# A change to a kernel

A Trainium2 kernel in raw Bass. Each change is traced through the code before it is run; then its result is given, and at the end why.

## The inputs

From the reference program:

~~~python
kernel_name = 'mk_adj_preln_d4_adj_r2_cad9c5'
~~~

The reference program's inputs, by name, type and shape:

~~~text
x: float32 [16, 512, 128]
adj: float32 [512, 512]
L0_gnn_W1: float32 [128, 128]
L0_gnn_b1: float32 [128]
L0_gnn_W2: float32 [128, 128]
L0_gnn_b2: float32 [128]
L1_gnn_Wg0: float32 [128, 128]
L1_gnn_bg0: float32 [128]
L1_gnn_Wg1: float32 [128, 128]
L1_gnn_bg1: float32 [128]
L1_gnn_Wih: float32 [4, 512, 128]
L1_gnn_Whh: float32 [4, 512, 128]
L1_gnn_bih: float32 [4, 512]
L1_gnn_bhh: float32 [4, 512]
L2_gnn_W1: float32 [256, 128]
L2_gnn_b1: float32 [256]
L2_gnn_g1: float32 [256]
L2_gnn_be1: float32 [256]
L2_gnn_W2: float32 [128, 256]
L2_gnn_b2: float32 [128]
L2_gnn_g2: float32 [128]
L2_gnn_be2: float32 [128]
L3_gnn_Wqkv: float32 [128, 384]
L3_gnn_Wo: float32 [128, 128]
~~~

## The kernel

This version passes the check below. Parts that the changes do not touch are left out, as marked.

~~~python
from contextlib import ExitStack, contextmanager
import concourse.bass as bass
from concourse import mybir
F32=mybir.dt.float32
BF16=mybir.dt.bfloat16
ALU=mybir.AluOpType
ACT=mybir.ActivationFunctionType
AX=mybir.AxisListType
P=128
N=512
NT=N//P
class Steps:
    def __init__(self, sem, base=0):
        self.sem, self.base, self.n = sem, base, 0
# ... lines 15 to 21 left out
def constants(nc, sem, ident, ones, below, sub):
    filled=sem("filled"); shaped=sem("shaped")
    with nc.Block() as block:
        @block.gpsimd
        def _(pool):
            for b in (ident,ones,below,sub):
# ... lines 28 to 33 left out
def laplacian(nc, sem, psum, ident, adj_dram, adj, adjT, deg, L):
    with ExitStack() as c:
        sb1=lambda n,s: c.enter_context(nc.sbuf_tensor(n,s,F32))
# ... lines 37 to 39 left out
        with nc.Block() as block:
# ... lines 41 to 63 left out
            def _(v):
# ... lines 65 to 80 left out
                link(nc.vector.reciprocal(st[:,5,:],st[:,4,:]))
# ... lines 82 to 84 left out
                link(nc.vector.reciprocal(st[:,6,:],st[:,5,:]))
# ... lines 86 to 141 left out
    if regime(m)==3: return (NT,0)
    if m>=2*P+PANEL: return (1,copies_of(2*P//PANEL))
    if p<0: return (NT-1,0)
    b=panel_block(p)
    return (NT-1,copies_of(p)) if b+m%PANEL-update_from(p)<NT-1 else (b,copies_of(p)+1)
def tridiagonalise(nc, sem, psum, ident, ones, below, sub, A0, A1_, V, tau, esub):
    with ExitStack() as c:
        sb1=lambda n,s: c.enter_context(nc.sbuf_tensor(n,s,F32))
        SLOTS=2*PANEL; Y_,C_,E_,X_,Z_,PC_,D_,G_=range(8); CW=G_+2*SLOTS; ROW0=64
        XG=sb1("vectors",[P,NT,CW]); prod=sb1("pair_products",[P,NT,2*SLOTS]); gp=sb1("norm_and_pair_parts",[P,2+2*SLOTS]); cprod=sb1("correction_products",[P,2,NT,2*SLOTS]); cor=sb1("correction",[P,2,NT])
        sq=sb1("small_products",[P,3,NT]); dp=sb1("dot_parts",[P,2]); px=sb1("A_x_col",[P,NT]); xm=sb1("x_below",[P,NT]); ym=sb1("y_below",[P,NT]); xq=sb1("x_by_shift",[P,NT]); xt=sb1("x_scaled",[P,NT]); yq=sb1("y_scaled",[P,NT]); ubh=sb1("half_bu",[P,NT]); sh=sb1("signed_unit",[P,1])
        junk=sb1("products",[P,NT,N]); s=sb1("refl",[P,2,10]); tiny=sb1("tiny",[P,1]); dsub=sb1("delta_sub",[P,NT,N])
        still=c.enter_context(nc.sbuf_tensor("zero_stream",[P,N],BF16))
        turned=sb1("pairs_and_turned",[P,NT,32+SLOTS])
        gta=sb1("pairs_rows",[P,N]); gtb=sb1("pairs_rows_neg",[P,N])
        x_ready=sem("x_ready"); turned_ready=sem("pairs_turned_ready"); nrm_ready=sem("norm_part_ready"); gp_ready=sem("pair_parts_ready"); h_ready=sem("sign_ready"); sh_ready=sem("signed_unit_ready"); xm_ready=sem("x_below_ready"); u_ready=sem("beta_ready"); y_ready=sem("y_ready"); c_ready=sem("A_col_ready"); dp_ready=sem("dot_parts_ready"); kap_ready=sem("kappa_ready"); pc_ready=sem("p_col_ready"); w_ready=sem("w_ready"); ds=sem("dve_step"); e_ready=sem("unit_col_ready")
        xrow_ps=sem("xrow_ps"); s2_ps=sem("s2_ps"); sel_ps=sem("rows_ps"); g_ps=sem("pair_dots_ps"); Ax_ps=sem("Ax_ps"); r_ready=sem("inverse_norm_ready"); dot_ps=sem("u_dots_ps"); master=sem("A_in_psum"); gt_ps=sem("pairs_rows_ps"); up_ps=sem("A_updated_ps"); rest_ps=sem("rest_ps")
        root=sem("root"); t2_ready=sem("twice_norm_ready"); ub_ready=sem("bu_ready"); ubh_ready=sem("half_bu_ready"); kept=sem("refl_kept"); gt_copied=sem("pairs_rows_copied"); A_copied=sem("A_copied"); squares=sem("rest_squares")
        MA=psum[0:4]; XR,GT=psum[4:6]
        LAST=N-1; PANELS=N//PANEL; TAIL=(NT-1)*P
        NORM=psum[6]; ROWS=psum[7][:,ROW0-2:ROW0+2+2*SLOTS]
        swapped=lambda a: a.rearrange("p (s e) -> p s e",e=2)[:,:,::-1]
        in_pairs=lambda a: a.rearrange("p (s e) -> p s e",e=2)
        def pair_dots(m): return psum[(7,7,4,1)[regime(m)]][:,0:2+2*SLOTS]
# ... lines 166 to 172 stand in the diff
            @block.tensor
            def _(pe):
                pe.wait_ge(x_ready,1)
                for t in range(NT):
                    nc.tensor.matmul(MA[t][:],ident[:],A0[:,t,:],start=True,stop=True).then_inc(master,1)
                def streamed(m, count):
                    t,copies=still_tile(m)
                    if count and copies: pe.wait_ge(A_copied,copies)
                    for _ in range(count):
                        nc.tensor.matmul(psum[t][:],still[:,0:P],still[:],start=False,stop=True,skip_group_check=True)
                def transposed(p):
                    pe.wait_ge(turned_ready,p+1)
# ... lines 185 to 187 left out
                    ins.then_inc(gt_ps,1)
                def updated(p, t):
# ... lines 190 to 192 left out
                    nc.tensor.matmul(MA[t][:,c0:N],gta[:,t*P:(t+1)*P],gtb[:,c0:N],start=False,stop=True,skip_group_check=True).then_inc(up_ps,1)
                def pivot(m): return ident[:,m%P:m%P+1].broadcast_to([P,P])
                def row_selected(m, t):
                    n=4+2*pending(m)[1] if pending(m) else 4
                    lo=PC_-X_ if m>=TAIL else 0
                    nc.tensor.matmul(in_pairs(ROWS[:,lo:n]),pivot(m),swapped(XG[:,t,X_+lo:X_+n]),start=True,stop=True).then_inc(sel_ps,1)
                def product(m, j, rows=None):
                    b=m//P; o=(j-pe_tiles(m)[0])*WIDE
                    pe.wait_ge(A_copied,copies_of(version(m)))
                    if PANEL<m<P+PANEL: pe.wait_ge(gt_copied,2*((m-1)//PANEL))
                    for t in range(NT-1,b-1,-1) if rows is None else rows:
                        ins=nc.tensor.matmul(ax(m)[:,o:o+WIDE],A[version(m)%2][:,t,j*P:(j+1)*P],XG[:,t,X_:X_+1].broadcast_to([P,WIDE]),start=t==NT-1,stop=t==b)
                    if j==pe_tiles(m)[0] and t==b: ins.then_inc(Ax_ps,1)
                def norm(m):
                    pe.wait_ge(nrm_ready,m)
                    if m>1: pe.wait_ge(kap_ready,m-1)
                    nc.tensor.matmul(norm2(m),ones[:],gp[:,0:1],start=True,stop=True).then_inc(s2_ps,1)
# ... lines 210 to 217 stand in the diff
                        ins=nc.tensor.matmul(in_pairs(pair_dots(m)[:,2+2*L[0]:2+2*L[1]]),XG[:,t,X_:X_+1].broadcast_to([P,P]),swapped(XG[:,t,G_+2*L[0]:G_+2*L[1]]),start=t==b,stop=t==NT-1)
                    ins.then_inc(g_ps,1)
                for m in range(1,N):
                    b=m//P; L=pending(m); tiles=pe_tiles(m); r=regime(m)
                    pe.wait_ge(x_ready,m)
                    if r<3:
                        if r==2: product(m,NT-1)
                        else:
# ... lines 226 to 237 stand in the diff
                        if ends_panel(m): transposed(m//PANEL-1)
                        if update_tile(m): updated(*update_tile(m))
                        streamed(m,streams(m)[0])
                        if r<2:
                            pe.wait_ge(dp_ready,m)
                            nc.tensor.matmul(dots(m),ones[:],dp[:],start=True,stop=True).then_inc(dot_ps,1)
                        else:
                            pe.wait_ge(y_ready,m)
                            for t in range(b,NT):
                                ins=nc.tensor.matmul(dots(m),V[:,t,m-1:m].broadcast_to([P,P]),XG[:,t,Y_:Y_+2],start=t==b,stop=t==NT-1)
                            ins.then_inc(dot_ps,1)
                    else:
                        pe.wait_ge(e_ready,m-TAIL+1)
                        if m==TAIL: pe.wait_ge(kap_ready,m-1)
                        nc.tensor.matmul(NORM[:,0:2],XG[:,NT-1,X_:X_+1].broadcast_to([P,P]),XG[:,NT-1,E_:X_+1],start=True,stop=True).then_inc(s2_ps,1)
# ... lines 253 to 255 left out
                        product(m,NT-1)
# ... lines 257 to 260 left out
                        nc.tensor.matmul(dots(m),V[:,NT-1,m-1:m].broadcast_to([P,P]),XG[:,NT-1,Y_:Y_+2],start=True,stop=True).then_inc(dot_ps,1)
                    if TAIL<=m+1<N:
# ... lines 263 to 269 left out
                for t in range(NT):
                    pe.wait_ge(squares,t+1)
                    ins=nc.tensor.matmul(XR[:],ones[:],dsub[:,t,:],start=t==0,stop=t==NT-1)
                ins.then_inc(rest_ps,1)
            @block.scalar
            def _(act):
                def pairs_turned(p):
# ... lines 277 to 279 left out
                    nc.scalar.activation(turned[:,sl,32:32+SLOTS].rearrange("p t (s e) -> p t s e",e=2),XG[:,sl,lo:lo+SLOTS].rearrange("p t (s e) -> p t s e",e=2)[:,:,:,::-1],ACT.Copy,scale=-1.0).then_inc(turned_ready,1)
                def rows_copied(p):
                    c0=panel_block(p)*P
                    act.wait_ge(gt_ps,p+1)
                    nc.scalar.copy(gta[0:SLOTS,c0:N],GT[0:SLOTS,c0:N]).then_inc(gt_copied,1)
                    nc.scalar.copy(gtb[0:SLOTS,c0:N],GT[32:32+SLOTS,c0:N]).then_inc(gt_copied,1)
                def tile_copied(p, t):
                    c0=PANEL*(p-p%2)
                    act.wait_ge(up_ps,copies_of(p)+(t-panel_block(p)+1))
                    nc.scalar.copy(A[(p+1)%2][:,t,c0:N],MA[t][:,c0:N]).then_inc(A_copied,1)
                def reflector_kept(q):
                    nc.scalar.copy(tau[:,q-1:q],s[:,q%2,T0:T0+1]).then_inc(kept,1)
                    nc.scalar.copy(esub[:,q-1:q],s[:,q%2,S_:S_+1]).then_inc(kept,1)
                for m in range(1,N):
                    i=m-1; b=m//P; sl=slice(b,NT); u=m%2; U_=G_+2*slot(m); wide=b<NT-1; r=regime(m)
# ... lines 295 to 301 stand in the diff
                    if wide: ins=nc.scalar.copy(xm[:,b+1:NT],XG[:,b+1:NT,X_])
                    ins.then_inc(xm_ready,1)
                    if r==0:
                        act.wait_ge(r_ready,m)
                        nc.scalar.activation(s[:,u,T2:T2+1],norm2(m),ACT.Identity,scale=s[:,u,R:R+1],bias=s[:,u,Y:Y+1]).then_inc(t2_ready,1)
                    if m>1: reflector_kept(m-1)
                    if r==3:
                        act.wait_ge(y_ready,m)
                        for t in range(b,NT):
                            ins=nc.scalar.activation(XG[:,t,PC_:PC_+1],XG[:,t,C_:C_+1],ACT.Identity,scale=s[:,u,S_:S_+1],bias=XG[:,t,Y_:Y_+1])
                        ins.then_inc(pc_ready,1)
                    act.wait_ge(u_ready,m)
                    if wide: nc.scalar.activation(XG[:,sl,U_],V[:,sl,i],ACT.Copy,scale=s[:,u,T0:T0+1]).then_inc(ub_ready,1)
                    act.wait_ge(ub_ready,m)
                    nc.scalar.activation(ubh[:,sl],XG[:,sl,U_],ACT.Copy,scale=-0.5).then_inc(ubh_ready,1)
                    if update_tile(m): tile_copied(*update_tile(m))
                    if ends_panel(m): rows_copied(m//PANEL-1)
                reflector_kept(LAST)
                p=PANELS-1
                pairs_turned(p); rows_copied(p); tile_copied(p,NT-1)
                act.wait_ge(A_copied,copies_of(PANELS)); act.wait_ge(kept,2*LAST)
            @block.vector
            def _(v):
# ... lines 325 to 327 left out
                k.inc(nc.vector.memset(XG[:],0.0)); k.inc(nc.vector.memset(tiny[:],TINY)); k.inc(nc.vector.memset(turned[:],0.0)); k.inc(nc.vector.memset(gp[:],0.0)); k.inc(nc.vector.memset(gta[:],0.0)); k.inc(nc.vector.memset(gtb[:],0.0)); k.inc(nc.vector.memset(still[:],0.0))
# ... lines 329 to 335 left out
                def close(q):
                    w=q%2; sl=slice(q//P,NT); early=TAIL<=q+1<N
                    col=lambda j: s[:,w,j:j+1]
                    w_at=G_+2*slot(q)+1
                    v.wait_ge(ubh_ready,q); v.wait_ge(pc_ready,q)
                    if q==LAST: v.wait_ge(dot_ps,q)
                    nc.vector.scalar_tensor_tensor(out=col(KAP),in0=col(S_),scalar=dots(q)[:,1:2],in1=dots(q)[:,0:1],op0=ALU.mult,op1=ALU.add).then_inc(kap_ready,1)
                    v.wait_ge(kap_ready,q)
                    if early:
                        k.inc(nc.vector.tensor_scalar(col(KAPH),col(KAP),-0.5,None,ALU.mult)); half_at=k.at()
                        v.wait_ge(sel_ps,q+1)
                    nc.vector.scalar_tensor_tensor(out=XG[:,sl,w_at],in0=ubh[:,sl],scalar=col(KAP),in1=XG[:,sl,PC_],op0=ALU.mult,op1=ALU.add).then_inc(w_ready,1)
                    if early:
                        v.wait_ge(ds,half_at)
                        at=4+2*slot(q)
                        k.inc(nc.vector.scalar_tensor_tensor(out=ROWS[:,at:at+1],in0=col(KAPH),scalar=ROWS[:,at+1:at+2],in1=ROWS[:,3:4],op0=ALU.mult,op1=ALU.add)); row_at[0]=k.at()
                def step(m):
                    i=m-1; b=m//P; sl=slice(b,NT); NB=NT-b; u=m%2; a=A[version(m)%2]; L=pending(m); wide=b<NT-1; tiles=pe_tiles(m); r=regime(m)
                    col=lambda j: s[:,u,j:j+1]
                    x,y,cc=XG[:,sl,X_],XG[:,sl,Y_],XG[:,sl,C_]
                    ALPHA=ROWS[:,1:2] if wide else NORM[:,0:1]
# ... lines 357 to 360 left out
                    done={}
                    def mark(name, ins):
                        k.inc(ins); done[name]=k.at()
                    def after(name):
                        v.wait_ge(ds,done[name])
                    def multiply(count):
                        for _ in range(min(count,len(longs))):
                            t=longs.pop(0)
                            mark("Ax",nc.vector.tensor_tensor_reduce(out=junk[:,t,m:N],in0=XR[:,m:N],in1=a[:,t,m:N],scale=1.0,scalar=0.0,op0=ALU.mult,op1=ALU.add,accum_out=px[:,t:t+1]))
                    def pair_parts():
                        if not L: return
                        v.wait_ge(ub_ready,m-1); v.wait_ge(w_ready,m-1)
                        link(nc.vector.tensor_tensor(prod[:,sl,0:n2],pairs(),x.unsqueeze(2).broadcast_to([P,NB,n2]),ALU.mult))
                        nc.vector.tensor_reduce(gp[:,2+2*L[0]:2+2*L[1]],prod[:,sl,0:n2].rearrange("p t k -> p k t"),AX.X,ALU.add).then_inc(gp_ready,1)
                    def inverse():
                        v.wait_ge(root,m)
                        ins=nc.vector.reciprocal(col(R),col(Y))
                        if r==0: ins.then_inc(r_ready,1)
                        else: mark("R",ins)
                    def sign():
                        if wide: v.wait_ge(*(g_ps,m-1) if L and r<2 else (sel_ps,m))
                        nc.vector.tensor_scalar(col(H),ALPHA,0.0,0.5,ALU.is_ge,ALU.subtract).then_inc(h_ready,1)
                    def twice_norm():
                        after("R")
                        nc.vector.scalar_tensor_tensor(out=col(T2),in0=col(R),scalar=norm2(m),in1=col(Y),op0=ALU.mult,op1=ALU.add).then_inc(t2_ready,1)
                    def shift():
                        v.wait_ge(t2_ready,m); v.wait_ge(h_ready,m)
                        mark("S",nc.vector.tensor_tensor(col(S_),col(T2),col(H),ALU.mult))
                    def by_both():
                        if not L: return
                        v.wait_ge(g_ps,m-1)
                        both=psum[7][:,0:2*ROW0].rearrange("p (q c) -> p q c",c=ROW0)[:,:,2+2*L[0]:2+2*L[1]]
                        mark("cp",nc.vector.tensor_tensor(cprod[:,:,sl,0:n2],pairs().unsqueeze(1).broadcast_to([P,2,NB,n2]),both.unsqueeze(2).broadcast_to([P,2,NB,n2]),ALU.mult))
                    def by_dots():
                        v.wait_ge(g_ps,m-1)
                        mark("cp",nc.vector.tensor_tensor(cprod[:,0,sl,0:n2],pairs(),pair_dots(m)[:,2+2*L[0]:2+2*L[1]].unsqueeze(1).broadcast_to([P,NB,n2]),ALU.mult))
                    def by_rows():
                        if wide: v.wait_ge(sel_ps,m)
                        k.inc(nc.vector.tensor_tensor(cprod[:,1,sl,0:n2],pairs(),ROWS[:,4+2*L[0]:4+2*L[1]].unsqueeze(1).broadcast_to([P,NB,n2]),ALU.mult))
                    def corrections():
                        if not L: return
                        after("cp")
                        mark("cor",nc.vector.tensor_reduce(cor[:,:,sl],cprod[:,:,sl,0:n2],AX.X,ALU.add))
                    def signed_unit():
                        v.wait_ge(h_ready,m)
                        nc.vector.tensor_scalar(sh[:],sub[:,b,i:i+1],col(H),None,ALU.mult).then_inc(sh_ready,1)
                    def reflector():
                        if r==3:
                            v.wait_ge(sh_ready,m-TAIL+1); v.wait_ge(t2_ready,m)
                            k.inc(nc.vector.scalar_tensor_tensor(out=V[:,sl,i],in0=sh[:],scalar=col(T2),in1=x,op0=ALU.mult,op1=ALU.add))
                            return
                        after("S")
                        k.inc(nc.vector.scalar_tensor_tensor(out=V[:,sl,i],in0=sub[:,sl,i],scalar=col(S_),in1=x,op0=ALU.mult,op1=ALU.add))
# ... lines 414 to 416 left out
                    def column_of_A():
                        if L: after("cor")
                        less(cc,a[:,sl,m],sl,1).then_inc(c_ready,1)
                    def first_rows_of_y():
                        if own:
                            after("Ax")
                            k.inc(less(XG[:,b:tiles[0],Y_],px[:,b:tiles[0]],slice(b,tiles[0]),0))
                    def last_rows_of_y():
                        v.wait_ge(Ax_ps,m)
                        less(XG[:,tiles[0]:NT,Y_],ax(m)[:,0:(len(tiles)-1)*WIDE+1:WIDE],slice(tiles[0],NT),0).then_inc(y_ready,1)
                    def dot_parts():
                        v.wait_ge(y_ready,m)
                        k.inc(nc.vector.tensor_tensor_reduce(out=sq[:,0,sl],in0=V[:,sl,i],in1=y,scale=1.0,scalar=0.0,op0=ALU.mult,op1=ALU.add,accum_out=dp[:,0:1]))
                        nc.vector.tensor_tensor_reduce(out=sq[:,1,sl],in0=V[:,sl,i],in1=cc,scale=1.0,scalar=0.0,op0=ALU.mult,op1=ALU.add,accum_out=dp[:,1:2]).then_inc(dp_ready,1)
                    def denominator():
                        after("S")
                        mark("N2",nc.vector.scalar_tensor_tensor(out=col(N2_),in0=col(S_),scalar=ALPHA,in1=col(S_),op0=ALU.add,op1=ALU.mult))
                    def inverses():
                        after("N2")
                        nc.vector.reciprocal(s[:,u,T0:T0+2],s[:,u,N2_:N2_+2]).then_inc(u_ready,1)
                    def p_column():
                        v.wait_ge(y_ready,m)
                        nc.vector.scalar_tensor_tensor(out=XG[:,sl,PC_],in0=cc,scalar=col(S_),in1=y,op0=ALU.mult,op1=ALU.add).then_inc(pc_ready,1)
                    def y_below():
                        v.wait_ge(y_ready,m)
                        mark("ym",nc.vector.tensor_tensor(ym[:,sl],y,below[:,sl,i],ALU.mult))
                    def x_by_shift():
                        v.wait_ge(xm_ready,m); v.wait_ge(u_ready,m)
                        mark("xq",nc.vector.tensor_tensor(xq[:,sl],xm[:,sl],col(Q).broadcast_to([P,NB]),ALU.mult))
                    def x_scaled():
                        after("xq")
                        mark("xt",nc.vector.tensor_tensor(xt[:,sl],xq[:,sl],col(T0).broadcast_to([P,NB]),ALU.mult))
                    def y_scaled():
                        after("ym")
                        mark("yq",nc.vector.scalar_tensor_tensor(out=yq[:,sl],in0=ym[:,sl],scalar=col(Q),in1=dsub[:,sl,m],op0=ALU.mult,op1=ALU.subtract))
                    if m>1: close(m-1)
                    if r<2:
# ... lines 454 to 464 stand in the diff
                    else:
                        v.wait_ge(ds,row_at[0])
                        by_rows(); inverse(); sign(); twice_norm(); by_dots(); signed_unit(); shift(); corrections(); reflector(); denominator()
                        column_of_A(); last_rows_of_y(); inverses(); y_below(); x_by_shift()
                        nc.vector.tensor_scalar(XG[:,sl,G_+2*slot(m)],V[:,sl,i],col(T0),None,ALU.mult).then_inc(ub_ready,1)
                        y_scaled(); x_scaled()
                    if m<LAST:
                        v.wait_ge(dot_ps,m); v.wait_ge(ds,max(done["xt"],done["yq"]))
                        nc.vector.scalar_tensor_tensor(out=XG[:,sl,X_],in0=xt[:,sl],scalar=dots(m)[:,0:1],in1=yq[:,sl],op0=ALU.mult,op1=ALU.subtract).then_inc(x_ready,1)
                for m in range(1,N):
                    if m%64==0: v.wait_ge(ds,k.at()); v.sem_clear(ds); k.n=0
                    step(m)
# ... lines 477 to 483 left out
                v.wait_ge(rest_ps,1)
# ... lines 485 to 489 left out
def diagonal_rows(nc, sem, psum, ident, A_cols, esub, d, e, neg_d, neg_e2, bound, k_index):
    with ExitStack() as c:
        sb1=lambda n,s: c.enter_context(nc.sbuf_tensor(n,s,F32))
# ... lines 493 to 536 left out
BLK=8
# ... lines 538 to 546 left out
def eigenvalues(nc, sem, psum, ident, neg_d, neg_e2, bound, k_index, lam, V, tau):
    with ExitStack() as c:
        sb1=lambda n,s: c.enter_context(nc.sbuf_tensor(n,s,F32))
        half_width=lambda n,s: c.enter_context(nc.sbuf_tensor(n,s,mybir.dt.bfloat16))
# ... lines 551 to 553 left out
        bias=sb1("sign_bias",[P,1]); sign=half_width("sturm_signs",[P,2,(BLK+1)*G2]); same=half_width("sign_kept",[P,2,BLK*G2]); ident_b=half_width("ident_flags",[P,P])
        tot=sb1("sturm_total",[P,8,GRID]); up=sb1("scale_up",[P,1]); down=sb1("scale_down",[P,1]); up2=sb1("scale_up_squared",[P,1])
        nb=sb1("n_below",[P,NT]); mark=sb1("products_mark",[P,2]); crow=sb1("count_rows",[P,P*GRID]); cmp=sb1("count_below",[P,P*GRID]); kept_rows=sb1("count_signs",[P,P*GRID]); gacc=sb1("sign_sums",[P,NT]); k_half=sb1("index_and_half",[P,NT])
# ... lines 557 to 565 left out
        with nc.Block() as block:
# ... lines 567 to 572 left out
            def _(pe):
# ... lines 574 to 606 left out
                def sweep(s):
# ... lines 608 to 612 left out
                    for h in range(BLOCKS):
                        if s==0 and 0<=h-FACTOR_START<FACTOR_STEPS: factor(h-FACTOR_START)
                        pe.wait_ge(signed,s*BLOCKS+(h+1))
                        nc.tensor.matmul(PAIR[h%2][:],ident_b[:],sign[:,h%2,G2:(BLK+1)*G2],start=True,stop=False)
                        nc.tensor.matmul(PAIR[h%2][:],ident_b[:],sign[:,h%2,0:BLK*G2],start=False,stop=True).then_inc(paired,1)
# ... lines 618 to 634 left out
            def _(act):
                def factor(i):
                    act.wait_ge(factor_ps,i+1)
                    q,part=divmod(i-1,3)
                    if i==0:
                        nc.scalar.copy(tcol[:,0],F[:,0:NT]).then_inc(tcol_sb,1)
                        nc.scalar.activation(tcol[:,1],F[:,0:NT],ACT.Copy,scale=-1.0).then_inc(factor_sb,1)
                        return
                    if i==1 or i==FACTOR_STEPS-1:
                        if i==1: act.wait_ge(factor_sb,1)
                        else: act.wait_ge(tcol_sb,1)
                        for b in range(NT):
                            out=M[0][:,b,:] if i==1 else tau[:,b*P:(b+1)*P]
                            ins=nc.scalar.activation(out,Fb(b),ACT.Copy,scale=tcol[:,1 if i==1 else 0,b:b+1])
# ... lines 649 to 654 left out
                def sweep(s):
# ... lines 656 to 659 left out
                    for h in range(BLOCKS):
                        act.wait_ge(ready,s*BLOCKS+(h+1))
                        if h>=2: act.wait_ge(paired,s*BLOCKS+(h-1))
                        nc.scalar.activation(sign[:,h%2],poly[:,h%2].rearrange("p u k -> p (u k)"),ACT.Sign,bias=bias[:,0:1]).then_inc(signed,1)
# ... lines 664 to 669 left out
                for g in range(NT-1):
                    if g: act.wait_ge(gsum,g)
                    nc.scalar.activation(kept_rows[:],crow[:],ACT.Sign,bias=k_half[:,g:g+1],scale=-1.0,accum_out=gacc[:,g:g+1]).then_inc(gsum,1)
                for s in range(1,SWEEPS+1): sweep(s)
            @block.vector
            def _(v):
# ... lines 676 to 682 left out
                def counts(s):
# ... lines 684 to 686 left out
                    def mark_rows():
                        nc.vector.memset(mark[:],0.0).then_inc(ready,1)
# ... lines 689 to 777 left out
                k.inc(nc.vector.memset(bias[:],SIGN_BIAS))
# ... lines 779 to 842 left out
                link(nc.vector.reciprocal(TMP,JUMP))
# ... lines 844 to 873 left out
                for _ in range(2):
# ... lines 875 to 885 left out
                    link(nc.vector.reciprocal(q(R_),q(W_)))
# ... lines 887 to 901 left out
def eigenvectors(nc, sem, psum, ident, d, e, lam, Z, Zt):
    with ExitStack() as c:
        sb1=lambda n,s: c.enter_context(nc.sbuf_tensor(n,s,F32))
# ... lines 905 to 919 left out
        with nc.Block() as block:
# ... lines 921 to 970 left out
            def _(v):
# ... lines 972 to 980 left out
                for j in range(NL):
# ... lines 982 to 984 left out
                    for u in range(LEAF):
# ... lines 986 to 995 left out
                        if first:
                            for dr in range(2):
                                r.inc(nc.vector.reciprocal(pivots(dr,j,0,going_on,w),less(dr,going_on,w)))
# ... lines 999 to 1004 left out
                        if j or not first:
                            for dr in range(2):
                                v.wait_ge(row,at[dr])
                                r.inc(nc.vector.reciprocal(pivots(dr,j,u,0,going_on),state[:,dr,0:going_on]))
# ... lines 1009 to 1013 left out
def vectors_from_factors(nc, sem, psum, ident, d, e, lam, lane, cut, ecut, Z, Zt):
    with ExitStack() as c:
        sb1=lambda n,s: c.enter_context(nc.sbuf_tensor(n,s,F32))
# ... lines 1017 to 1022 left out
        MN,MXP,NRM,Y,R,INV,ZL,RHO,VU,VAL,ACTV,REM,SGN,T0,T1=range(15)
        ZLS,RHOS,SIGNS,DECIDES,KEEPS,TAKES,CHOSEN,SIZE=(six[:,i] for i in range(8))
        place=lambda l: LANES-l
        with nc.Block() as block:
# ... lines 1027 to 1040 left out
            def _(act):
# ... lines 1042 to 1054 left out
                nc.scalar.activation(sc(Y),sc(NRM),ACT.Sqrt).then_inc(rt,1)
# ... lines 1056 to 1061 left out
            def _(v):
# ... lines 1063 to 1157 left out
                link(nc.vector.reciprocal(sc(R),sc(Y)))
                k.inc(nc.vector.tensor_scalar(SIGNS,SIGNS,1.0,None,ALU.add))
                link(nc.vector.tensor_tensor(sc(R),sc(R),sc(NRM),ALU.mult))
                link(nc.vector.tensor_tensor(sc(R),sc(R),sc(Y),ALU.add))
                link(nc.vector.tensor_scalar(sc(R),sc(R),0.5,None,ALU.mult))
# ... lines 1163 to 1165 left out
                link(nc.vector.reciprocal(sc(INV),sc(R)))
# ... lines 1167 to 1182 left out
def back_transform(nc, sem, psum, ident, V, TT, U, UT, prm, w, raw):
    with ExitStack() as c:
        sb1=lambda n,s: c.enter_context(nc.sbuf_tensor(n,s,F32))
        VT=sb1("VT",[P,NT,N]); W=sb1("W1",[P,N]); W2=sb1("W2",[P,N])
        ld=sem("param_loaded"); vt_ps=sem("VT_ps"); vt_sb=sem("VT_sb"); w_ps=sem("W1_ps"); w_sb=sem("W1_sb"); w2_ps=sem("W2_ps"); w2_sb=sem("W2_sb"); up_ps=sem("U_change_ps"); u_sb=sem("U_changed"); ut_ps=sem("UT_ps"); ut_sb=sem("UT_sb")
        CHANGE=(psum[0],psum[1],psum[2],psum[4]); TURN=psum[5:7]
        done_with=lambda x: sum(x_+1 for x_ in range(x))
        with nc.Block() as block:
# ... lines 1191 to 1194 left out
            def _(pe):
                for x,b in enumerate(reversed(range(NT))):
# ... lines 1197 to 1207 left out
                    for t in range(b,NT):
                        nc.tensor.matmul(CHANGE[t][:],VT[:,b,t*P:(t+1)*P],W2[:],start=True,stop=True).then_inc(up_ps,1)
# ... lines 1210 to 1224 left out
            def _(v):
                loc=sem("bt_local")
                for x,b in enumerate(reversed(range(NT))):
# ... lines 1228 to 1231 left out
                    if x: v.wait_ge(up_ps,done_with(x))
                    nc.vector.tensor_copy(W2[:],psum[7][:]).then_inc(w2_sb,1)
                    for k,t in enumerate(range(b,NT)):
                        v.wait_ge(up_ps,done_with(x)+k+1)
# ... lines 1236 to 1240 left out
def symmetric_eigenvectors(nc, sem, psum, ident, ones, prm, adj, adjT, deg, U, UT, wih, whh, keep, until_arranged):
    with ExitStack() as c:
# ... lines 1243 to 1252 left out
        constants(nc,sem,ident,ones,below,sub)
        laplacian(nc,sem,psum,ident,prm["adj"],adj,adjT,deg,A)
        tridiagonalise(nc,sem,psum,ident,ones,below,sub,A,U,V,tau,esub)
# ... lines 1256 to 1331 left out
ROWS={"L1_gnn_bih":(0,16),"L1_gnn_bhh":(16,16),"L0_gnn_b1":(32,1),"L2_gnn_b1":(33,2),"L2_gnn_g1":(35,2),"L2_gnn_be1":(37,2),"L2_gnn_b2":(39,1),"L2_gnn_g2":(40,1),"L2_gnn_be2":(41,1),"L1_gnn_bg0":(42,1)}
# ... lines 1333 to 1336 left out
def graph_layers(nc, sem, psum, X, H, U, UT, adj, adjT, deg, w, ones, ident, AhT, bias1, HT):
# ... lines 1338 to 1340 left out
    MEAN,DIF,VAR,Y_,Q,RS,NB=range(7)
    with ExitStack() as c:
        sb1=lambda n,s: c.enter_context(nc.sbuf_tensor(n,s,F32))
# ... lines 1344 to 1346 left out
        both=lambda n: (sem(n+"_spectral"),sem(n+"_gcn"))
# ... lines 1348 to 1350 left out
        AGG,HID,OUT,Y=psum[0:2],psum[2:4],psum[4:6],psum[6:8]
        with nc.Block() as block:
            @block.tensor
            def _(pe):
                def layer(L, g, M1, Wa, Wb, finish):
# ... lines 1356 to 1378 left out
                    for j in range(NT):
                        if g4+j>=2: pe.wait_ge(y_sb[L],g4+j-1)
                        elif L==GC: pe.wait_ge(y_sb[SP_],B)
                        for t in range(NT):
                            if L==SP_:
                                ins=nc.tensor.matmul(Y[j%2][:],UT[:,t,j*P:(j+1)*P],os[:,t].rearrange("p u d -> p (u d)"),start=t==0,stop=t==NT-1)
                            else:
                                ins=nc.tensor.matmul(Y[j%2][:],os[:,t,j,:],adjT[:,t,:],start=t==0,stop=t==NT-1)
                        ins.then_inc(y_ps[L],1)
                def rowsums():
                    pe.wait_ge(rowsum_ready,1); pe.wait_ge(y_sb[SP_],NT-1)
                    for t in range(NT):
                        ins=nc.tensor.matmul(Y[0][:,t*P:(t+1)*P],rs[:,t:t+1].broadcast_to([P,P]),ident[:],start=True,stop=True)
                    ins.then_inc(rowsum_ps,1)
                    pe.wait_ge(bias_ready,1)
                def inverse_roots():
                    pe.wait_ge(dis_ready,1); pe.wait_ge(y_sb[GC],NT-1)
                    for t in range(NT):
                        ins=nc.tensor.matmul(Y[0][:,t*P:(t+1)*P],gs[:,3,t:t+1].broadcast_to([P,P]),ident[:],start=True,stop=True)
# ... lines 1398 to 1402 left out
            def _(act):
# ... lines 1404 to 1406 left out
                def normalise(n, g, u):
                    if u==0: act.wait_ge(coef[n],g+1)
                    if n==1 and u==0: act.wait_ge(agg_ps[SP_],(g+1)*GROUP)
                    for t in range(NT):
                        nc.scalar.activation(H[:,t,g*GROUP+u,:],X[:,t,g*GROUP+u,:],ACT.Relu,bias=st[:,n,NB,t,u:u+1],scale=st[:,n,RS,t,u:u+1]).then_inc(h_ready[n],1)
# ... lines 1412 to 1417 left out
                def hidden(L, b):
# ... lines 1419 to 1421 left out
                    if L==SP_:
                        act.wait_ge(hid_ps[L],b+1)
                        nc.scalar.activation(hd[:,u%2],HID[u%2][:],ACT.Relu,bias=b1).then_inc(hid_sb[L],1)
# ... lines 1425 to 1439 left out
                for g in range(NG):
# ... lines 1441 to 1449 left out
                    for j in range(NT):
                        act.wait_ge(y_ps[GC],g*GROUP+j+1)
                        nc.scalar.activation(HT[:,g*GROUP+j,:],Y[j%2][:],ACT.Relu).then_inc(y_sb[GC],1)
                act.wait_ge(y_sb[GC],B)
            @block.vector
            def _(v):
# ... lines 1456 to 1474 left out
                def coefficients(n, g):
                    s=lambda i: st[:,n,i]
                    v.wait_ge(root[n],g+1); v.wait_ge(var_ready[n],g+1)
                    link(nc.vector.reciprocal(s(Q),s(Y_)))
# ... lines 1479 to 1481 left out
                    link(nc.vector.reciprocal(s(RS),s(Q)))
# ... lines 1483 to 1494 left out
                for g in range(NG):
# ... lines 1496 to 1502 left out
                    if g==1:
                        v.wait_ge(rowsum_ps,1)
                        nc.vector.tensor_scalar(bias1[:],Y[0][:],bg0,None,ALU.mult).then_inc(bias_ready,1)
                    if g+1<NG: coefficients(0,g+1)
                    for j in range(NT):
                        v.wait_ge(y_ps[SP_],g4+j+1)
                        xs=X[:,j,g4:g4+GROUP,:].rearrange("p u d -> p (u d)")
                        nc.vector.tensor_tensor(xs,xs,Y[j%2][:],ALU.add).then_inc(y_sb[SP_],1)
# ... lines 1511 to 1515 left out
                for g in range(NG):
                    g4=g*GROUP
                    if g==1:
                        v.wait_ge(deg_root,1); v.wait_ge(deg_ready,1)
                        chain(nc.vector.reciprocal(gs[:,2],gs[:,1]))
# ... lines 1521 to 1523 left out
                        nc.vector.reciprocal(gs[:,3],gs[:,2]).then_inc(dis_ready,1)
# ... lines 1525 to 1534 left out
                    if g==1:
# ... lines 1536 to 1539 left out
                        nc.vector.tensor_copy(row[:],Y[0][:]).then_inc(row_copied,1)
# ... lines 1541 to 1544 left out
def recurrent_layer(nc, sem, psum, HT, WihT, WhhT, gate_bias):
    I,F_,G,O=range(4)
# ... lines 1547 to 1566 left out
    with ExitStack() as c:
        sb1=lambda n,s: c.enter_context(nc.sbuf_tensor(n,s,F32))
# ... lines 1569 to 1572 left out
        bank=lambda p,u,g: psum[4*u+g][:,0:width(p)]
# ... lines 1574 to 1576 left out
        with nc.Block() as block:
# ... lines 1578 to 1601 left out
            def _(act):
                def tail(n):
                    p,j,s,u=steps[n]; w=width(p)
                    act.wait_ge(cell,n+1)
                    nc.scalar.activation(th[:,u,0:w],C[:,u,0:w],ACT.Tanh,scale=0.5).then_inc(tc,1)
                for n,(p,j,s,u) in enumerate(steps):
                    if n>=2: act.wait_ge(st,n-1)
                    for i,g in enumerate(GATES):
# ... lines 1610 to 1612 left out
                        ins=nc.scalar.activation(gt[:,u,g,0:width(p)],bank(p,u,g),ACT.Tanh,bias=gate_bias[:,0 if g==G else 1,k:k+1],scale=1.0 if g==G else 0.5)
# ... lines 1614 to 1645 left out
def add_transposed(nc, sem, tag, psum, ident, HT, X, st, scale, bias):
    with ExitStack() as c:
        sb1=lambda n,s: c.enter_context(nc.sbuf_tensor(n+tag,s,F32))
# ... lines 1649 to 1651 left out
        MEAN,DIF,VAR,Y,Q,RS,NB=(st[:,i] for i in range(7))
        with nc.Block() as block:
            @block.scalar
            def _(act):
                for b in range(B):
                    if b>=3: act.wait_ge(tp,b-2)
                    nc.scalar.activation(q[:,b%3],HT[:,b,:],ACT.Identity,bias=bias,scale=scale).then_inc(stg,1)
                act.wait_ge(vr,1)
                nc.scalar.activation(Y,VAR,ACT.Sqrt).then_inc(rt,1)
# ... lines 1661 to 1669 left out
            def _(v):
# ... lines 1671 to 1694 left out
                link(nc.vector.reciprocal(Q,Y))
                link(nc.vector.tensor_tensor(Q,Q,VAR,ALU.mult))
                link(nc.vector.tensor_tensor(Q,Q,Y,ALU.add))
                link(nc.vector.tensor_scalar(Q,Q,0.5,None,ALU.mult))
                link(nc.vector.reciprocal(RS,Q))
                nc.vector.scalar_tensor_tensor(out=NB,in0=MEAN,scalar=-1.0,in1=RS,op0=ALU.mult,op1=ALU.mult).then_inc(co,1)
                v.wait_ge(co,1)
def batchnorm_layers(nc, sem, psum, ident, HT, H, HQ, AhT, W1T, W2T, cols, X, st):
    with ExitStack() as c:
        sb1=lambda n,s: c.enter_context(nc.sbuf_tensor(n,s,F32))
        Pm=[HT,sb1("pre1",[P,B,N])]; st1=sb1("bn_stats1",[P,2,B,6]); st2=sb1("bn_stats2",[P,B,6]); ag=sb1("bn_aggr",[P,3,2]); co=sb1("bn_coef",[P,8,3]); scl=sb1("bn_scale",[P,3]); bia=sb1("bn_bias",[P,3])
        def coefficients(tag, lo, hi, stats):
# ... lines 1707 to 1709 left out
            VAR,Y,R,Z,RS=(co[:,i,lo:hi] for i in range(5))
            with nc.Block() as block:
                @block.scalar
                def _(act):
                    act.wait_ge(vr,1)
                    nc.scalar.activation(Y,VAR,ACT.Sqrt).then_inc(rt,1)
                @block.vector
                def _(v):
# ... lines 1718 to 1724 left out
                    link(nc.vector.reciprocal(R,Y))
                    link(nc.vector.tensor_tensor(R,R,VAR,ALU.mult))
                    link(nc.vector.tensor_tensor(R,R,Y,ALU.add))
                    link(nc.vector.tensor_scalar(R,R,0.5,None,ALU.mult))
                    link(nc.vector.reciprocal(RS,R))
# ... lines 1730 to 1732 left out
        with ExitStack() as c2:
            sb2=lambda n,s: c2.enter_context(nc.sbuf_tensor(n,s,F32))
            a=sb2("bn_agg",[P,2,N]); bs=sb2("ln_bn_2",[P,2,NT,GROUP,6]); ls=sb2("ln_stats_2",[P,2,8,NT,GROUP])
            MEAN,DIF,VAR_,Y_,Q,RS_,NB=range(7)
            tps=sem("bn0_turned_ps"); added=sem("bn0_added"); stats=sem("bn0_ln_stats"); step=sem("bn0_ln_step"); var_ready=sem("bn0_ln_var"); root=sem("bn0_ln_root"); coef=sem("bn0_ln_coef"); h_ready=sem("bn0_h_ready")
            aps=sem("bn1_agg_ps"); asb=sem("bn1_agg_sb"); pps=sem("bn1_ps"); psb=sem("bn1_sb"); sts=sem("bn1_stats")
            TURN,AGG,PRE=psum[0:2],psum[2:4],psum[4:8]
# ... lines 1740 to 1742 left out
            with nc.Block() as block:
# ... lines 1744 to 1766 left out
                def _(act):
# ... lines 1768 to 1770 left out
                    def normalise(b):
                        g,u=divmod(b,GROUP)
                        act.wait_ge(coef,g+1)
                        for t in range(NT):
                            nc.scalar.activation(H[:,t,b,:],X[:,t,b,:],ACT.Relu,bias=ls[:,g%2,NB,t,u:u+1],scale=ls[:,g%2,RS_,t,u:u+1]).then_inc(h_ready,1)
                    def kept(b):
                        for f in range(2):
                            act.wait_ge(pps,2*b+f+1)
                            nc.scalar.activation(Pm[f][:,b,:],PRE[2*(b%2)+f][:],ACT.Identity,bias=cols[:,33+f:34+f]).then_inc(psb,1)
# ... lines 1780 to 1793 left out
                def _(v):
# ... lines 1795 to 1817 left out
                    def coefs(g):
                        s=lambda i: ls[:,g%2,i]
                        v.wait_ge(root,g+1); v.wait_ge(var_ready,g+1)
                        link(nc.vector.reciprocal(s(Q),s(Y_)))
# ... lines 1822 to 1824 left out
                        link(nc.vector.reciprocal(s(RS_),s(Q)))
# ... lines 1826 to 1841 left out
        with ExitStack() as c2:
            r=c2.enter_context(nc.sbuf_tensor("bn_relu",[P,2,2,N],F32))
            rel=sem("bn2_relu"); ops=sem("bn2_ps"); osb=sem("bn2_sb"); sts=sem("bn2_stats")
            with nc.Block() as block:
                @block.scalar
                def _(act):
                    for j in range(0,B//2):
                        for u in range(2):
                            act.wait_ge(ops,j*2)
                            for f in range(2):
                                nc.scalar.activation(r[:,u,f],Pm[f][:,j*2+u,:],ACT.Relu,bias=bia[:,f:f+1],scale=scl[:,f:f+1]).then_inc(rel,1)
# ... lines 1853 to 1871 left out
        add_transposed(nc,sem,"_bn",psum,ident,HQ,X,st,scale=scl[:,2:3],bias=bia[:,2:3])
def attention(nc, sem, psum, ident, adj, H, st, Wqkv, Wo, X, out):
    with ExitStack() as c:
        sb1=lambda n,s: c.enter_context(nc.sbuf_tensor(n,s,F32))
# ... lines 1876 to 1878 left out
        names=("mask","wT_ps","wT_sb","w2_ps","w2_sb","hT_ps","hT_sb","g_ps","g_sb","vo_ps","vo_sb","s_ps","s_sb","least","probs","pT_ps","pT_sb","z_ps","inv","added","stored","normed","scaled","normed_late")
        S={n:sem("att_"+n) for n in names}
# ... lines 1881 to 1886 left out
        with nc.Block() as block:
# ... lines 1888 to 1896 left out
            def _(pe):
# ... lines 1898 to 1904 left out
                def project(b):
                    pe.wait_ge(S["hT_sb"],b+1)
                    nc.tensor.matmul(psum[1][:],Wqk[:],hT[:,b%2],start=True,stop=True).then_inc(S["g_ps"],1)
# ... lines 1908 to 1948 left out
            def _(act):
# ... lines 1950 to 1953 left out
                def normalise(b, t):
                    nc.scalar.activation(H[:,t,b,:],X[:,t,b,:],ACT.Relu,bias=st[:,6,t,b:b+1],scale=st[:,5,t,b:b+1]).then_inc(S["normed"],1)
# ... lines 1956 to 1958 left out
                for n in range(TILES+2):
                    b,t=divmod(n,NT)
                    if n<TILES:
                        act.wait_ge(S["least"],n+1)
                        if n>=3: act.wait_ge(S["pT_ps"],n-2)
                        nc.scalar.activation(pr[:,n%3,0:w(t)],masked[:,n%3,0:w(t)],ACT.Exp,bias=least[:,b,t:t+1],scale=-1.0,accum_out=total[:,b,t:t+1]).then_inc(S["probs"],1)
# ... lines 1965 to 1971 left out
            def _(v):
                def projections(b):
                    v.wait_ge(S["g_ps"],b+1)
# ... lines 1975 to 1979 left out
                def add(b):
                    v.wait_ge(S["probs"],(b+1)*NT)
                    nc.vector.reciprocal(inv[:,b],total[:,b]).then_inc(S["inv"],1)
# ... lines 1983 to 2012 left out
    def sem(name):
        made.append(nc.alloc_semaphore(name=name)); return made[-1]
# ... lines 2015 to 2018 left out
def build(nc, args, out):
    with ExitStack() as c:
        sb=lambda n,s: c.enter_context(nc.sbuf_tensor(n,s,F32))
        psum=[c.enter_context(nc.psum_tensor(f"ps{i}",[P,512],F32)) for i in range(8)]
        ident=sb("ident",[P,P]); ones=sb("ones",[P,P]); deg=sb("deg",[P,NT])
# ... lines 2024 to 2026 left out
        with semaphores(nc) as sem:
            w,raw=symmetric_eigenvectors(nc,sem,psum,ident,ones,args,adj,adjT,deg,U,UT,wih,whh,c,until_arranged)
# ... lines 2029 to 2034 left out
        with ExitStack() as c2:
            HT=c2.enter_context(nc.sbuf_tensor("h_features",[P,B,N],F32))
            graph_layers(nc,sem,psum,X,H,U,UT,adj,adjT,deg,w,ones,ident,AhT,bias1,HT)
# ... lines 2038 to 2057 left out
~~~

## The check

Each version is built for the chip and then run in the instruction-level simulator with its race detector on. The run must end, and the outputs must be finite and agree with the reference within bounds. A version can fail by a data race, a semaphore race, a deadlock, NaN or inf, wrong values, a read of memory that it has not written, or a refusal by the build. The simulator fills memory that was never written with NaN and refuses most reads of bytes that still belong to an earlier tile. The race detector takes semaphore waits and drains, with what follows from them, as order. Queue order serves between TensorE's matmuls and transposes, except in the row-tile case below; on another engine it does not order a compute instruction's write after an earlier compute instruction's read, whatever the distance. It also counts as data races, when nothing orders them, two engines on one PSUM bank and 32-partition quadrant, reads included; two matmuls from different row tiles of one tiling mode into one bank and quadrant; and two Pool instructions in which different Q7 cores both read or both write the same 16 partitions, the cores being counted from each operand's start partition. A wait on an engine's compute instruction covers its earlier compute instructions. Most reads of SBUF or PSUM bytes last written under another tensor's name are refused, padding included.

## Change 1, to the kernel above

~~~diff
--- before.py
+++ after.py
@@ -166,7 +166,9 @@
         def dots(m): return NORM[:,2:4] if m<TAIL else psum[0][:,0:2]
         WIDE=P
         def ax(m): return psum[0][:,WIDE:2*WIDE] if m>=TAIL else psum[5 if m<P+PANEL else 0][:,0:2*WIDE]
-        def norm2(m): return NORM[:,1:2] if m>=TAIL else NORM[:,0:1]
+        def summed_with_pairs(m): return 1<m<2*P
+        def norm2(m): return psum[7][:,1:2] if summed_with_pairs(m) else NORM[:,1:2] if m>=TAIL else NORM[:,0:1]
+        def norms_before(m): return min(m,1)+max(0,m+1-2*P)
         A=(A0,A1_)
         Y,R,H,T2,N2_,S_,T0,Q,KAP,KAPH=range(10)
         with nc.Block() as block:
@@ -210,8 +212,8 @@
                 def pair_sums(m):
                     L=pending(m)
                     if not L: return
-                    pe.wait_ge(gp_ready,m-1)
-                    nc.tensor.matmul(in_pairs(pair_dots(m)[:,2+2*L[0]:2+2*L[1]]),ones[:],swapped(gp[:,2+2*L[0]:2+2*L[1]]),start=True,stop=True).then_inc(g_ps,1)
+                    pe.wait_ge(gp_ready,m-1); pe.wait_ge(nrm_ready,m)
+                    nc.tensor.matmul(in_pairs(pair_dots(m)[:,0:2+2*L[1]]),ones[:],swapped(gp[:,0:2+2*L[1]]),start=True,stop=True).then_inc(g_ps,1)
                 def pair_products(m):
                     L=pending(m); b=m//P
                     for t in range(b,NT):
@@ -226,12 +228,12 @@
                             for t in range(b,NT):
                                 ins=nc.tensor.transpose(XR[:,t*P:(t+1)*P],XG[:,t,X_:X_+1].broadcast_to([P,P]),ident[:])
                             ins.then_inc(xrow_ps,1)
-                        norm(m)
-                        if r==0: product(m,NT-1)
+                        if not summed_with_pairs(m): norm(m)
+                        if r==0: product(m,NT-1,range(NT-1,NT-3,-1))
                         if m>1: pe.wait_ge(ub_ready,m-1); pe.wait_ge(w_ready,m-1)
                         row_selected(m,b)
                         if r==2: pair_products(m)
-                        if r==0: pair_sums(m)
+                        if r==0: pair_sums(m); product(m,NT-1,range(NT-3,b-1,-1))
                         if r==1:
                             product(m,NT-1,range(NT-1,NT-2,-1)); pair_sums(m); product(m,NT-1,range(NT-2,b-1,-1))
                         product(m,NT-2)
@@ -295,7 +297,8 @@
                     act.wait_ge(x_ready,m)
                     if wide: nc.scalar.activation(sq[:,2,sl],XG[:,sl,X_],ACT.Square,accum_out=gp[:,0:1]).then_inc(nrm_ready,1)
                     if ends_panel(m): pairs_turned(m//PANEL-1)
-                    act.wait_ge(s2_ps,m)
+                    if summed_with_pairs(m): act.wait_ge(g_ps,m-1)
+                    else: act.wait_ge(s2_ps,norms_before(m))
                     nc.scalar.activation(s[:,u,Y:Y+1],norm2(m),ACT.Sqrt,bias=tiny[:,0:1]).then_inc(root,1)
                     if TAIL<=m+1<N: nc.scalar.copy(XG[:,NT-1,E_:E_+1],ident[:,(m+1)%P:(m+1)%P+1]).then_inc(e_ready,1)
                     ins=nc.scalar.activation(xm[:,b:b+1],XG[:,b,X_:X_+1],ACT.Copy,scale=below[:,b,i:i+1])
@@ -454,11 +457,11 @@
                         pair_parts()
                         v.wait_ge(A_copied,copies_of(version(m))); v.wait_ge(xrow_ps,m)
                     if r==0:
-                        multiply(1); inverse(); multiply(1); sign(); by_both(); shift(); corrections(); reflector(); column_of_A()
+                        multiply(2); inverse(); sign(); by_both(); corrections(); shift(); reflector(); column_of_A()
                         first_rows_of_y(); denominator(); last_rows_of_y(); inverses(); dot_parts(); x_by_shift(); y_below(); x_scaled(); y_scaled(); p_column()
                     elif r==1:
-                        multiply(1); inverse(); twice_norm(); sign(); by_both(); shift(); corrections(); reflector(); denominator(); column_of_A()
-                        first_rows_of_y(); inverses(); last_rows_of_y(); x_by_shift(); dot_parts(); y_below(); x_scaled(); y_scaled(); p_column()
+                        multiply(1); sign(); by_both(); inverse(); corrections(); twice_norm(); column_of_A(); first_rows_of_y(); shift(); reflector(); denominator()
+                        last_rows_of_y(); inverses(); x_by_shift(); dot_parts(); y_below(); x_scaled(); y_scaled(); p_column()
                     elif r==2:
                         by_rows(); inverse(); sign(); twice_norm(); by_dots(); shift(); corrections(); reflector(); denominator()
                         v.wait_ge(A_copied,copies_of(version(m))); column_of_A(); last_rows_of_y(); inverses(); y_below(); x_by_shift(); y_scaled(); x_scaled(); p_column()
~~~

### Trace

1. The hunks, in order.
 - Hunk 1 (166): `norm2(m)` becomes `psum[7][:,1:2]` for 1<m<256. `summed_with_pairs` and `norms_before` are new.
 - Hunk 2 (210): `pair_sums` also waits `nrm_ready,m`. Its output is widened to `pair_dots(m)[:,0:2+2*L[1]]` and its input to `gp[:,0:2+2*L[1]]`.
 - Hunk 3 (226): `norm(m)` is skipped for 1<m<256. The regime 0 product of tile 3 is split around `pair_sums`.
 - Hunk 4 (295): the ACT wait before Sqrt becomes `g_ps,m-1` or `s2_ps,norms_before(m)`.
 - Hunk 5 (454): the Vector order changes in regimes 0 and 1.

2. Hunk 1 and 2, which column holds the norm? The output view `in_pairs` keeps order and the input view `swapped` reverses each pair. So output column 0 is the sum of `gp[:,1]` and column 1 is the sum of `gp[:,0]`. `gp[:,0:1]` receives the Square accumulator, and column 1 holds the zero of `nc.vector.memset(gp[:],0.0)`. `psum[7][:,1:2]` is therefore the squared norm, and the value is right.

3. Hunk 2, are all bytes read by the widened matmul written? Columns 2 to 2+2*L[0] hold the memset zero or parts from an earlier step, both ordered by `gp_ready`. Their sums land in columns that `by_both` does not read, since it starts at 2+2*L[0]. ACT's write of column 0 is covered by `pe.wait_ge(nrm_ready,m)`. The operand stays an SBUF fp32 stream into one bank, so it is legal in form.

4. Hunk 3, does every 1<m<256 still make a norm? `pair_sums` returns early when `pending(m)` is empty, and `pending` is left out. The waits `g_ps,m-1` in `by_both` count one increment per step from m=2, so pending is nonempty there: m=2 gives g_ps 1, m=3 gives 2, m=255 gives 254. The counts fit.

5. Hunk 3, the split product. In regime 0 with b=0 the first call takes t=3,2 with `start` at 3, and the second takes t=1,0 with `stop` at 0. `Ax_ps` is raised only at `t==b`, which is in the second call. In between come matmuls into `ROWS` and `pair_dots`, both in bank 7, while `ax(m)` is bank 5. The open group's bits are not touched, because first_mm clears only its own bank.

6. Hunk 4, counts of `s2_ps`. It is incremented at m=1, then from m=256 on. `norms_before(1)`=1, `norms_before(256)`=2, `norms_before(384)`=130, while the increments through 384 number 1+129=130. These agree for the printed wait. Other users of `s2_ps` could sit in left-out lines.

7. Is there a cycle at m=2? PE's `pair_sums` needs `gp_ready` 1, from `pair_parts`, which needs `ub_ready` 1 and `w_ready` 1 from `close(1)`. It also needs `nrm_ready` 2, which ACT raises right after `x_ready` 2. ACT then waits `g_ps` 1, which PE raises, and Vector waits `root` 2 in `inverse`. No back edge appears among the printed lines.

8. Hunk 1 moves a read to another bank, so the readers of bank 7 need listing. Vector's `sign()` reads `ALPHA=ROWS[:,1:2]`, which is bank 7 for wide steps. Vector's `by_both()` reads `psum[7][:,0:2*ROW0]`. ACT's Sqrt now reads `psum[7][:,1:2]`, and in regime 0 ACT's `activation(s[:,u,T2:T2+1],norm2(m),...)` reads it too. In regime 1 Vector's `twice_norm` also reads it. Before the change the ACT reads fell on `NORM`, bank 6. All of them span 128 partitions, so every quadrant is shared.

9. Regime 0, a step such as m=2 (u=0, `wide` true). PE raises `g_ps` to 1. ACT waits `g_ps,1`, reads bank 7 for Sqrt and raises `root`. Vector runs `multiply(2)`, then `inverse()` with `v.wait_ge(root,m)`, so Sqrt itself precedes any later Vector read. That pair is ordered.
 `inverse()` then increments `r_ready`. Next, Vector's `sign()` waits only `g_ps,m-1` and reads bank 7, and `by_both()` reads bank 7 as well. ACT waits `r_ready,m` and reads `norm2(m)` in bank 7. Does anything order ACT's read against `sign` and `by_both`? ACT does not wait `h_ready` before it, and Vector waits `t2_ready` only in `shift()`, which now comes after `by_both(); corrections()`. Nothing orders them: ACT and Vector read one bank and quadrant together.

10. Regime 1, a middle step such as m=200. Vector's order is now `multiply(1); sign(); by_both(); inverse()`. `sign` waits `g_ps,m-1`, exactly what ACT's Sqrt waits for. Both read bank 7 after the same increment, and Vector takes `root` only later, in `inverse()`. ACT's Sqrt and Vector's `sign` and `by_both` are unordered as well. The Trainium skill's PSUM page states that ScalarE reading with VectorE reading on one bank and quadrant raises the collision error even at disjoint columns, so different columns (1 and 63) do not help.

11. Could an unseen line close it? The ACT lines between the Sqrt and the T2 activation are printed: the copy of `E_`, the `xm` copies, and the `r_ready` wait. The Vector functions `sign`, `by_both` and `shift` are printed whole. The race stands on printed code, provided regime 0 or regime 1 holds some m in 2..255, as the pair code in both requires.

12. Remaining places. Does PE's next write to bank 7 meet a late ACT read? `row_selected(m)` waits `ub_ready,m-1` and `w_ready,m-1`. These follow `shift(m-1)`, which took `t2_ready`, and so the ACT reads are done. That closes. Regime 1's `column_of_A(); first_rows_of_y()` before `reflector` uses `cor` and `px`, both marked and awaited. `denominator` reads ALPHA after `S`, behind `t2_ready`, so it is ordered.

13. Weighing. Values, counts and progress hold as far as printed. The fault is that moving the norm into bank 7 puts ACT reads beside Vector's `sign` and `by_both` reads with no semaphore between, in both regimes and as early as the second reflector. It depends on missing order rather than on luck of values, so the race detector should report it first. The forecast is a data race by a PSUM bank conflict.

Verdict before the run: it fails with a data race (chance of passing: 4 in 100).

### Result

The version failed with a data race.

~~~text
PsumBankConflict: PSUM bank conflict (core 0): Activation READ(ps7) and the earlier DVE READ(ps7) both use PSUM bank 7, partitions 0-31, and nothing orders them: the earlier instruction is DVE instruction #103 and engine Activation is only synchronized with DVE instructions through #101.
Prior Instruction I-20985 : DVE TensorTensor wait:S[pair_dots_ps]>=1 out=[dt.float32@correction_products_set:[[256, 128], [32, 8], [1, 2]]] in=[dt.float32@vectors_set+19:[[156, 128], [0, 2], [39, 4], [1, 2]], dt.float32@ps7_set+14:[[512, 128], [64, 2], [0, 4], [1, 2]]] op=AluOpType.mult  update:S[dve_step]++1
Current Instruction I-13770 : ACT Activation wait:S[inverse_norm_ready]>=2 out=[dt.float32@refl_set+3:[[20, 128], [1, 1]]] in=[dt.float32@ps7_set+1:[[512, 128], [1, 1]], dt.float32@refl_set:[[20, 128], [1, 1]], dt.float32@refl_set+1:[[20, 128], [1, 1]], 0] func=ActivationFunctionType.Identity  update:S[twice_norm_ready]++1
~~~

## Trying a fix

Step 9 found it: DVE #103 is `by_both`, `pair_dots_ps` 1 gives m=2, and ACT's `twice_norm_ready` update meets it on `ps7`; `inverse_norm_ready` 2 covers DVE only through #101, `inverse`. The repair: Vector waits `t2_ready` in regime 0, and `root` in step 10's regime 1, before `sign`.

~~~diff
--- before.py
+++ after.py
@@ -458,8 +458,8 @@
                         v.wait_ge(A_copied,copies_of(version(m))); v.wait_ge(xrow_ps,m)
                     if r==0:
-                        multiply(2); inverse(); sign(); by_both(); corrections(); shift(); reflector(); column_of_A()
+                        multiply(2); inverse(); v.wait_ge(t2_ready,m); sign(); by_both(); corrections(); shift(); reflector(); column_of_A()
                         first_rows_of_y(); denominator(); last_rows_of_y(); inverses(); dot_parts(); x_by_shift(); y_below(); x_scaled(); y_scaled(); p_column()
                     elif r==1:
-                        multiply(1); sign(); by_both(); inverse(); corrections(); twice_norm(); column_of_A(); first_rows_of_y(); shift(); reflector(); denominator()
+                        multiply(1); inverse(); sign(); by_both(); corrections(); twice_norm(); column_of_A(); first_rows_of_y(); shift(); reflector(); denominator()
                         last_rows_of_y(); inverses(); x_by_shift(); dot_parts(); y_below(); x_scaled(); y_scaled(); p_column()
                     elif r==2:
~~~

In regime 0 both ACT reads of bank 7 end before `sign`; in regime 1 `inverse` takes `root` first, and ACT reads that bank no more in the step. ACT needs only `r_ready` for its T2 value, so the new wait closes no cycle, and no count changes. The remaining risk is a second fault at a left-out use of `s2_ps`, or one resting on the dropped `kap_ready` wait of `norm`. A pass is likely. Chance of passing: 85 in 100.

The patched version passed the check.

The run confirms that the patch cures the reported race and that the check finds no other; it was not run on a chip. Regime 1's reordering was never tested alone. The patch gives up the overlap of ACT's T2 read with `sign` and `by_both`, and the change's early `sign` and `by_both` in regime 1. At m=1 the new wait is not needed, since `norm2(1)` is in bank 6. Another place to mend: in regime 0, put `twice_norm` on Vector in place of ACT's T2 activation, with `inverse` marking `"R"` there.

## Why change 1 failed

Before the change, ACT's reads of the norm fell on `NORM`, bank 6, while `sign()` and `by_both()` used bank 7, so these lines needed no order between them.

The rule is in the message, and the Trainium skill's PSUM page agrees: a ScalarE read together with a VectorE read on one bank and quadrant raises the collision error, and the readers mostly get wrong data. A chip would be harmed whenever the two reads overlap in time; not run.

The trace in hindsight. Step 9 decided it, naming the reported pair.

Step 5 is false: "`Ax_ps` is raised only at `t==b`, which is in the second call". The increment also needs `j==pe_tiles(m)[0]`. In regimes 0 to 2 the call `product(m,NT-2)` with `o=(j-pe_tiles(m)[0])*WIDE` implies that value is at most 2, so j=3 does not raise it there; in regime 0 it comes in a later product. Step 7 is false in "`ub_ready` 1 and `w_ready` 1 from `close(1)`": ACT raises `ub_ready` for wide steps, and of these two `close` raises only `w_ready`. Neither touches the fault.

Step 10's regime 1 race was not reported by a run, though its lines support it; placing m=200 in regime 1 rests on the left-out `regime`. The patched version has neither race. Step 6's s2 totals recount to 130.

To carry over. When a value moves to another PSUM bank, list every access to it on each engine and check that each is ordered against every other engine's accesses to the same 32-partition quadrants of the new bank, reads at other columns included.
